# A change to a kernel

A Trainium2 kernel in raw Bass. Each change is traced through the code before it is run; then its result is given, and at the end why.

## The inputs

From the reference program:

~~~python
kernel_name = 'mk_seq_preln_d2_jaxref_r8_6e454f'
~~~

The reference program's inputs, by name, type and shape:

~~~text
L0_attn_x: float32 [8, 512, 128]
L0_attn_Wq: float32 [128, 128]
L0_attn_bq: float32 [128]
L0_attn_Wk: float32 [128, 128]
L0_attn_bk: float32 [128]
L0_attn_Wv: float32 [128, 128]
L0_attn_bv: float32 [128]
L0_attn_Wo: float32 [128, 128]
L0_attn_bo: float32 [128]
L0_attn_W1: float32 [128, 512]
L0_attn_b1: float32 [512]
L0_attn_W2: float32 [512, 128]
L0_attn_b2: float32 [128]
L0_attn_g1: float32 [128]
L0_attn_beta1: float32 [128]
L0_attn_g2: float32 [128]
L0_attn_beta2: float32 [128]
L0_ffn_Wr: float32 [128, 16]
L0_ffn_br: float32 [16]
L0_ffn_W1: float32 [16, 128, 512]
L0_ffn_b1: float32 [16, 512]
L0_ffn_W2: float32 [16, 512, 128]
L0_ffn_b2: float32 [16, 128]
L1_attn_w_qkv: float32 [384, 128]
L1_attn_b_qkv: float32 [384]
L1_attn_w1_write: float32 [64, 128]
L1_attn_w2_write: float32 [64, 128]
L1_attn_w1_read: float32 [64, 128]
L1_attn_w2_read: float32 [64, 128]
L1_attn_w_out: float32 [128, 128]
L1_attn_b_out: float32 [128]
L1_attn_decay_logits: float32 [16]
L1_attn_bias_scale: float32 [16]
L1_ffn_router_w: float32 [8, 128]
L1_ffn_w1: float32 [8, 512, 128]
L1_ffn_b1: float32 [8, 512]
L1_ffn_w2: float32 [8, 128, 512]
L1_ffn_b2: float32 [8, 128]
~~~

## The kernel

This version passes the check below. Parts that the changes do not touch are left out, as marked.

~~~python
from contextlib import ExitStack
import numpy as np
import concourse.bass as bass
from concourse import mybir
F32 = mybir.dt.float32
BF16 = mybir.dt.bfloat16
I32 = mybir.dt.int32
ALU = mybir.AluOpType
ACT = mybir.ActivationFunctionType
AX_X = mybir.AxisListType.X
P = 128
D = 128
B, S = 8, 512
T = S // P
H = 16
HD = D // H
# ... lines 17 to 19 left out
E0, E1 = 16, 8
EPS = 1e-5
PARTS = 3
PAIRS = PARTS * PARTS
STACK = PAIRS * HD
# ... lines 25 to 27 left out
CAP = TOK
ROW = D + 1
KR0 = STACK + 2
def sem(signal):
    return signal[0]
def per_turn(signal):
    return signal[1]
def turn(signal, i, n):
    return signal[0], i * signal[1] + (n + signal[2])
# ... lines 37 to 51 stand in the diff
def build(nc, ins, out):
    ctx = ExitStack()
    with ctx:
        def sb(name, shape, dt=F32):
            return ctx.enter_context(nc.sbuf_tensor(name, shape, dt))
        def dram(name, shape, dt):
            return nc.dram_tensor(name, shape, dt).ap()
        X = sb("X", [P, B * T, D])
# ... lines 60 to 63 left out
        XN = sb("XN", [P, T, D])
        YN = sb("YN", [P, T, D])
        YT = sb("YT", [P, S])
# ... lines 67 to 78 left out
        with ExitStack() as inner:
            W1 = inner.enter_context(nc.sbuf_tensor("L0_W1", [P, E0, F + FC + D], F32))
            W2 = inner.enter_context(nc.sbuf_tensor("L0_W2", [P, E0, FC, D], F32))
            route = Route(nc, inner, common, "L0", E0)
# ... lines 83 to 86 left out
def load_inputs(nc, ins, c):
    loaded, made = c["loaded"], c["made"]
# ... lines 89 to 96 stand in the diff
            pool.memset(c["half"][:, :], -0.5)
            pool.memset(c["eps"][:, :], EPS)
            pool.wait_ge(made, 1)
            pool.affine_select(out=c["ident"][:, :], in_=c["ident"][:, :], compare_op=ALU.not_equal, fill=1.0,
                               base=0, pattern=[[-1, P]], channel_multiplier=1)
def spread(rows):
    return rows[:, :].unsqueeze(1).to_broadcast([rows.shape[0], H, S])
# ... lines 104 to 106 left out
def norm_measure(dve, c, norm, i, j, src):
    if j > 0:
        dve.wait_ge(*turn(norm["out"], i, j * T))
    for t in range(T):
        dve.bn_stats(c["stat"][:, t, :], src(t)).then_inc(sem(norm["stats"]), 1)
    dve.wait_ge(*turn(norm["stats"], i, (j + 1) * T))
    dve.memset(c["pad"][:, :], 0.0)
    for t in range(T):
        dve.bn_aggr(c["mv"][:, t, :], c["stat"][:, t, :]).then_inc(sem(norm["mean"]), 1)
def norm_root(pool, c, norm, i, j):
    pool.wait_ge(*turn(norm["mean"], i, (j + 1) * T))
    pool.tensor_tensor(c["ve"][:, :], c["mv"][:, :, 1], c["eps"][:, :], ALU.add).then_inc(sem(norm["eps_added"]), 1)
    pool.wait_ge(*turn(norm["eps_added"], i, j + 1))
    pool.tensor_tensor(c["rstd"][:, :], c["ve"][:, :], c["half"][:, :], ALU.pow).then_inc(sem(norm["rstd"]), 1)
# ... lines 121 to 130 left out
def stack_left(sp, stack, parts_d, signal, first):
    _, n, columns = stack.shape
    src = parts_d.rearrange("a (d h) s -> (a d) (h s)", h=H)[:, first * columns:(first + n) * columns]
    sp.dma_start(stack, src.unsqueeze(1).to_broadcast([src.shape[0], PARTS, n * columns])).then_inc(sem(signal), 16)
def stack_right(sp, stack, parts_d, signal, first):
    rows, n, columns = stack.shape
# ... lines 137 to 140 left out
class Route:
    def __init__(self, nc, ctx, c, tag, E):
        def sb(name, shape, dt=F32):
            return ctx.enter_context(nc.sbuf_tensor(f"{tag}_{name}", shape, dt))
# ... lines 145 to 178 left out
        self.x_d = nc.dram_tensor(f"{tag}_xd", [E * CAP, ROW], F32).ap()
        self.y_d = nc.dram_tensor(f"{tag}_yd", [CH * TOK + (self.NT + E) * P, D], F32).ap()
# ... lines 181 to 186 left out
        self.MADE = 12
        self.n = 0
    def signals(self, sig):
# ... lines 190 to 195 left out
    def constants(self, pool, made):
        exact = dict(allow_small_or_imprecise_dtypes=True)
        E = self.E
        pool.iota(self.desc[:, :, :], pattern=[[0, T], [-1, E]], base=E, channel_multiplier=0, **exact).then_inc(made, 1)
        pool.iota(self.dest[:, :, :], pattern=[[P, NG], [TOK, CH]], base=0, channel_multiplier=1).then_inc(made, 1)
        pool.iota(self.origin[:, :], pattern=[[CAP, E]], base=0, channel_multiplier=0, **exact).then_inc(made, 1)
        pool.iota(self.cursor[:, :], pattern=[[CAP, E]], base=0, channel_multiplier=0, **exact).then_inc(made, 1)
        pool.iota(self.column[:, 0:1], pattern=[[0, 1]], base=0, channel_multiplier=1, **exact).then_inc(made, 1)
        pool.iota(self.column[:, 1:2], pattern=[[0, 1]], base=0, channel_multiplier=P, **exact).then_inc(made, 1)
        pool.iota(self.spare[:, :], pattern=[[P, self.NT]], base=CH * TOK, channel_multiplier=1, **exact).then_inc(made, 1)
        pool.memset(self.tiles[:, :, 0:E], 0.0).then_inc(made, 1)
        pool.memset(self.ones[:, :], 1.0).then_inc(made, 1)
        pool.memset(self.ones32[:, :], 1.0).then_inc(made, 1)
        pool.memset(self.tri[:, :], 1.0).then_inc(made, 1)
        pool.wait_ge(made, 11)
        pool.affine_select(out=self.tri[:, :], in_=self.tri[:, :], compare_op=ALU.is_gt, fill=0.0,
                           base=0, pattern=[[1, P]], channel_multiplier=-1).then_inc(made, 1)
    def blank(self, pool, rows, made):
        pool.memset(rows[:, :, 0:D], 0.0).then_inc(made, 1)
        pool.iota(rows[:, :, D:ROW].bitcast(I32), pattern=[[P, self.E], [0, 1]], base=CH * TOK + self.NT * P,
                  channel_multiplier=1).then_inc(made, 1)
# ... lines 217 to 230 left out
    def scale(self, dve, i, ts, opening=False):
        if ts[0] == 0:
            dve.wait_ge(*turn(self.rooted, i, 1))
            dve.wait_ge(*turn(self.turned, i, 0))
            if not opening:
                dve.wait_ge(*turn((self.put, 16 * CH * T, 0), i, 0))
            dve.tensor_copy(self.XN[:, :, :, D:ROW].rearrange("p t k o -> p t (k o)").bitcast(I32),
                            self.dest[:, bass.ds(i * T, T), :]).then_inc(sem(self.scaled), 1)
        for t in ts:
            dve.tensor_scalar(self.XN[:, t, :, 0:D], over(self.tile_of(i, t), 1, CH), self.mv[:, t, 0:1],
                              self.rstd[:, t:t + 1], ALU.subtract, ALU.mult).then_inc(sem(self.scaled), 1)
# ... lines 242 to 342 left out
def layer0_attention(nc, ins, c, r, expert_w1, expert_w2):
    with ExitStack() as ctx:
        def sb(name, shape, dt=F32):
            return ctx.enter_context(nc.sbuf_tensor(f"a_{name}", shape, dt))
        signals, flags = [], []
        def sig(name, per=1, start=1):
            signals.append((ctx.enter_context(nc.semaphore(f"a_{name}")), per, start))
            return signals[-1]
        def flag(name):
            flags.append(ctx.enter_context(nc.semaphore(f"a_{name}")))
            return flags[-1]
        NQ = H // QUAD
# ... lines 355 to 357 left out
        BANKS = 3
        LOGITS = H * T
        X, XN, YN, YT, ident = c["X"], c["XN"], c["YN"], c["YT"], c["ident"]
        W = sb("W", [P, 6, D])
        W1 = sb("W1", [P, F])
        W2 = sb("W2", [P, FC, D])
        cols = sb("cols", [P, 8])
        b1c = sb("b1c", [P, FC])
        bv = sb("bv", [P, D])
        bo = sb("bo", [P, D])
        b2 = sb("b2", [P, D])
        rope = sb("rope", [P, 4, S])
        rot = sb("rot", [P, 2, 2, S])
        part = sb("part", [P, 2, PARTS, S], BF16)
# ... lines 372 to 374 left out
        KS = w1_rows[0:KR0, half_row:2 * half_row].bitcast(BF16).rearrange("p (h s) -> p h s", h=H)
        w2_rows = expert_w2[:, :, :, :].rearrange("p e f d -> p (e f d)")
        blank = w2_rows[:, 0:E0 * ROW].rearrange("p (e c) -> p e c", e=E0)
        one = sb("one", [2, S], BF16)
# ... lines 379 to 399 left out
        FB = [ctx.enter_context(nc.psum_tensor(f"a_F{n}", [P, S], F32)) for n in range(BANKS)]
        PC = ctx.enter_context(nc.psum_tensor("a_PC", [P, S], F32))
# ... lines 402 to 408 stand in the diff
        valued, vdone, vplaced = sig("valued"), sig("vdone"), sig("vplaced")
# ... lines 410 to 415 left out
        summed, high, rest, mid, low = (sig(name, 2) for name in ("summed", "high", "rest", "mid", "low"))
# ... lines 417 to 426 left out
        r_made, blanked, cleared = flag("r_made"), flag("blanked"), flag("cleared")
# ... lines 428 to 440 left out
        readers = {"turned": (yT, lambda n: 1), "projected": (lifted, lambda n: n + 1), "v": (vdone, lambda n: 1),
# ... lines 442 to 445 left out
        def order_of(tail, n1, n2, routed, before):
            uses = [use for u in range(UNITS) for use in pieces(u, tail, n1, n2, routed)]
# ... lines 448 to 454 stand in the diff
        def turns(eng, run):
# ... lines 456 to 462 left out
        closing = dict(zip(LAST, [("ffn", -2, 1)] + LAST))
# ... lines 464 to 467 left out
        def ahead(i, g, u, n1):
            k, n = 1 + (u + AHEAD) // UQ, (u + AHEAD) % UQ
            if not has_quad(g, k, n1):
# ... lines 471 to 498 stand in the diff
                for g in range(NQ):
                    sp.wait_ge(*turn(stacked[g], n, 0))
                    hold()
                for z, (parts_d, stored) in enumerate(((q_d, q_stored), (k_d, k_stored))):
                    sp.wait_ge(*turn(low, n, z + 1))
                    store_parts_of(sp, parts_d, part[:, z], 0, 0, S, stored)
# ... lines 505 to 507 left out
            def stack(n, g):
                hs = slice(QUAD * g, QUAD * g + QUAD)
                stack_left(sp, QS[0:STACK, hs, :], q_d, stacked[g], QUAD * g)
                stack_right(sp, KS[0:STACK, hs, :], k_d, stacked[g], QUAD * g)
# ... lines 512 to 514 left out
            def stack_max(i, g):
                sp.wait_ge(*turn(mset, i, g + 1))
                for n in range(2):
# ... lines 518 to 525 stand in the diff
                if n1:
                    store_parts(i + 1)
                    quad_scored(i, 0)
                    stack(i + 1, 0)
                for g in range(1, NQ):
                    if has_quad(g, 1, n1):
                        stack_max(*next_quad(i, g))
                    if n1:
                        quad_scored(i, g)
                        stack(i + 1, g)
# ... lines 536 to 540 left out
            sp.dma_start(expert_w1[:, :, F + FC:], ins["L0_b2"].partition_broadcast(P)).then_inc(loads, 16)
            sp.dma_start(expert_w1[:, :, F:F + FC], ins["L0_b1"]).then_inc(loads, 16)
            for n in range(4):
                es = slice(n * E0 // 4, (n + 1) * E0 // 4)
                sp.dma_start(expert_w1[:, es, 0:F], ins["L0_w1"][:, es, :]).then_inc(loads, 16)
            sp.wait_ge(*turn(pv, B - 1, 2 * NQ))
            for n in range(4):
                es = slice(n * E0 // 4, (n + 1) * E0 // 4)
# ... lines 549 to 575 stand in the diff
                                   ).then_inc(sem(biased), 1)
            def bias_more(i):
# ... lines 578 to 580 left out
            def add_up(i):
                pool.wait_ge(*turn(summed_up, i, 1))
# ... lines 583 to 605 stand in the diff
                if n2:
                    norm_root(pool, c, norm, i + 2, 0)
                    bias_tokens(i + 2)
                    norm_root(pool, c, norm, i + 2, 1)
                if routed:
                    r.put_rows(pool, i - 2)
# ... lines 612 to 618 stand in the diff
            norm_root(pool, tail_c, tail_norm, B - 1, 0)
            bias_more(B - 1)
            r.put_rows(pool, B - 2)
            add_up(B - 1)
            r.root(pool, B - 1)
            r.put_rows(pool, B - 1)
# ... lines 625 to 632 stand in the diff
                    act.wait_ge(*turn(turned, b, 1))
                    act.wait_ge(*turn(valued, b, 0))
                    act.activation(YT[:, :], PC[:, :], ACT.Identity, scale=cols[:, 4:5], bias=cols[:, 5:6]
                                   ).then_inc(sem(yT), 1)
                elif kind == "projected":
                    act.wait_ge(*turn(projected, b, n + 1))
                    act.wait_ge(*turn(low, b, 0))
                    act.activation(rot[:, n // 2, n % 2, :], PC[:, :], ACT.Identity, bias=cols[:, n:n + 1]
                                   ).then_inc(sem(lifted), 1)
                elif kind == "at":
                    act.wait_ge(*turn(at_turned, b, 1))
                    act.activation(ATT[:, :], PC[:, :], ACT.Copy).then_inc(sem(attT), 1)
# ... lines 645 to 650 left out
                elif kind == "hidden":
                    act.wait_ge(*turn(hidden, b, n + 1))
                    act.wait_ge(*turn(ffn, b, 0))
                    act.activation(hT[:, n, :], PC[:, :], ACT.Relu, bias=b1c[:, n:n + 1]).then_inc(sem(relu), 1)
            def high_part(z, b):
                act.wait_ge(*turn(summed, b, z + 1))
                act.wait_ge(*turn((q_stored, k_stored)[z], b, 0))
                act.activation(part[:, z, 0, :], rot[:, z, 0, :], ACT.Copy).then_inc(sem(high), 1)
            def middle_part(z, b):
                act.wait_ge(*turn(rest, b, z + 1))
                act.activation(part[:, z, 1, :], rot[:, z, 1, :], ACT.Copy).then_inc(sem(mid), 1)
            def minus_max(i, g):
                act.wait_ge(*turn(mturned, i, g + 1))
                act.wait_ge(*turn(mstacked, i, 32 * (g - 1)))
                act.activation(less[:, g % 2, :], TB[0:2 * QUAD, :], ACT.Copy).then_inc(sem(mset), 1)
            def copy_values(i, g):
                act.wait_ge(*turn(pv, i, 2 * g + 2))
                act.wait_ge(*turn(pvturned, i, g))
                act.activation(pvs[:, :], PV[:, :], ACT.Copy).then_inc(sem(pvcopied), 1)
            def place_values(i):
                act.wait_ge(*turn(vdone, i, 1))
                act.wait_ge(*turn(pv, i, 0))
# ... lines 673 to 685 stand in the diff
                    for j in range(UQ):
                        u = UQ * g + j
                        for kk in range(2):
                            act.wait_ge(*turn(scored, i, 2 * u + kk + 1))
                            act.wait_ge(*turn(pv, i, 2 * g - 1 + j // QUAD))
                            act.activation(PT[:, j, kk, :], ST[:, kk, :], ACT.Exp).then_inc(sem(exped), 1)
                        if j == 5 and has_quad(g, 1, n1):
                            minus_max(*next_quad(i, g))
                        for use in pieces(u, tail, n1, n2, routed):
                            evacuate(use, i)
# ... lines 696 to 710 left out
            act.wait_ge(cleared, 16)
            turns(act, run)
            copy_values(B - 1, NQ - 1)
            for use in LAST:
                evacuate(use, B)
                if use[0] == "r_logits":
                    r.exponentials(act, B + use[1])
        @block.vector
        def _(dve):
            dve.memset(V[:, :, :, :], 0.0).then_inc(vmade, 1)
# ... lines 721 to 729 stand in the diff
                return lambda t: tile_of(X, i, t)
            def measure(i, j):
                norm_measure(dve, c, norm, i, j, (lambda t: XN[:, t, :]) if j else x_tile(i))
            def scale(i, j):
                if j:
                    dve.wait_ge(*turn(turned, i, 0))
                    norm_scale(dve, c, norm, i, j, lambda t: YN[:, t, :], lambda t: XN[:, t, :])
                else:
# ... lines 738 to 744 stand in the diff
                                  ALU.add).then_inc(sem(vdone), 1)
            def residual(i):
# ... lines 747 to 749 left out
                dve.tensor_tensor(XA[:, :, :], PC[:, :].rearrange("p (t d) -> p t d", d=D),
# ... lines 751 to 766 left out
            def maximum(i, n):
                h, t = n // T, n % T
                dve.wait_ge(*turn(filled, i, n + 1))
                dve.tensor_reduce(M[:, t, h:h + 1], FB[n % BANKS][:, :], AX_X, ALU.max).then_inc(sem(maxed), 1)
            def part_max(i, g):
# ... lines 772 to 776 left out
                dve.scalar_tensor_tensor(parted[:, :, QUAD:], m, -1.0, parted[:, :, 0:QUAD], ALU.mult,
                                         ALU.subtract).then_inc(sem(mlow), 1)
            def attend(i, g):
                dve.wait_ge(*turn(pvturned, i, g + 1))
                heads = TB[:, :].rearrange("p (t j e) -> p t j e", t=T, e=32)
                dve.reciprocal(rec[:, :, :], heads[:, :, :, HD]).then_inc(sem(inv), 1)
                dve.wait_ge(*turn(inv, i, g + 1))
# ... lines 784 to 795 stand in the diff
            for n in range(2 * UQ, 2 * UQ + 2 * AHEAD):
# ... lines 797 to 844 left out
            for part_of in "bcd":
                r.choose(dve, B - 2, part_of, PC)
            tail_scale(B - 1)
            for part_of in "efgh":
                r.choose(dve, B - 2, part_of, PC)
            sum_up(B - 1)
            route_measure(B - 1)
            r.scale(dve, B - 1, range(0, T))
            for part_of in "abcdefgh":
# ... lines 854 to 867 stand in the diff
                    norm_wait(pe, norm, b, 1)
                    front(prev, use, i)
                    for t in range(T):
                        last = pe.transpose(PC[:, t * P:(t + 1) * P], YN[:, t, :], ident[:, :])
                    last.then_inc(sem(turned), 1)
                elif kind == "projected":
                    if n == 0:
                        pe.wait_ge(*turn(yT, b, 1))
                    front(prev, use, i)
                    pe.matmul(PC[:, :], W[:, n, :], YT[:, :], start=True, stop=True).then_inc(sem(projected), 1)
# ... lines 878 to 942 left out
            def values(i, g, kt):
                if kt % 2 == 0:
                    pe.wait_ge(*turn(exped, i, 2 * UQ * g + UQ * (kt // 2 + 1)))
                if kt == 0:
                    pe.wait_ge(*turn(vplaced, i, 1))
                    pe.wait_ge(*turn(pvcopied, i, g))
                for j in range(QUAD):
                    last = pe.matmul(PV[32 * j:32 * j + 32, :], V[:, kt, QUAD * g + j, :],
                                     PT[:, QUAD * (kt // 2) + j, kt % 2, :], start=(kt == 0), stop=(kt == T - 1))
                if kt % 2:
                    last.then_inc(sem(pv), 1)
            def turn_values(i, g):
                pe.wait_ge(*turn(pvcopied, i, g + 1))
                pe.wait_ge(*turn(attn, i, g))
                for t in range(T):
                    last = pe.transpose(TB[:, t * P:(t + 1) * P], pvs[:, t * P:(t + 1) * P], ident[:, :])
                last.then_inc(sem(pvturned), 1)
            def scores(i, g, j):
# ... lines 961 to 963 left out
                for kk in range(2):
                    kt = 2 * w + kk
# ... lines 966 to 975 stand in the diff
            for n in range(2 * UQ, 2 * UQ + 2 * AHEAD):
# ... lines 977 to 1014 left out
def layer1_attention(nc, ins, c):
    with ExitStack() as ctx:
        def sb(name, shape, dt=F32):
            return ctx.enter_context(nc.sbuf_tensor(f"c_{name}", shape, dt))
        signals, flags = [], []
        def sig(name, per=1, start=1):
            signals.append((ctx.enter_context(nc.semaphore(f"c_{name}")), per, start))
            return signals[-1]
        def flag(name):
            flags.append(ctx.enter_context(nc.semaphore(f"c_{name}")))
            return flags[-1]
        NQ = H // QUAD
# ... lines 1027 to 1029 left out
        BUFFERS = 4
        X, XN, ident = c["X"], c["XN"], c["ident"]
# ... lines 1032 to 1035 left out
        cols = sb("cols", [P, 2])
        qcol = sb("qcol", [P, 1])
        bv = sb("bv", [P, D])
        bo = sb("bo", [P, D])
# ... lines 1040 to 1049 left out
        part = sb("part", [P, BUFFERS, PARTS, S], BF16)
# ... lines 1051 to 1058 left out
        KS = sb("KS", [P, H, S], BF16)
# ... lines 1060 to 1086 left out
        INC = ctx.enter_context(nc.psum_tensor("c_INC", [P, S], F32))
        DIAG = ctx.enter_context(nc.psum_tensor("c_DIAG", [P, S], F32))
        PAST31 = ctx.enter_context(nc.psum_tensor("c_PAST31", [P, S], F32))
        PAST2 = ctx.enter_context(nc.psum_tensor("c_PAST2", [P, S], F32))
        ST = ctx.enter_context(nc.psum_tensor("c_ST", [P, 2, S], F32))
        PV = ctx.enter_context(nc.psum_tensor("c_PV", [P, S], F32))
        TB = ctx.enter_context(nc.psum_tensor("c_TB", [P, S], F32))
# ... lines 1094 to 1096 left out
        weights, made, table_made, made2 = flag("weights"), flag("made"), flag("table_made"), flag("made2")
        norm = norm_signals(sig, 1)
        turned, xT = sig("turned"), sig("xT")
        made_qk, projected = sig("made_qk", 2), sig("projected", 2)
        high, mid, rest, low = sig("high", 2), sig("mid", 2), sig("rest", 2), sig("low", 2)
        valued, vdone, vplaced = sig("valued"), sig("vdone"), sig("vplaced")
        pointed, points = sig("pointed", 8), sig("points", 8)
        product, crossed, squared = sig("product", 4), sig("crossed", 2), sig("squared", 2)
        summed, root, unit = sig("summed", 4), sig("root", 4), sig("unit", 2)
# ... lines 1106 to 1142 left out
        OPEN = ([("turned", 1, 0)] + [("points", 1, n) for n in range(8)] + [("qk", 1, 0), ("qk", 1, 1), ("v", 1, 0)]
                + [("line", 1, n) for n in range(5)])
        NEXT = [use for p in range(SPOTS * NQ) for use in pieces(p, False, False, True)]
        ROOMS = [PV, INC, DIAG, PAST31, PAST2, TB, ST[:, 0, :], ST[:, 1, :]]
        opening = dict(zip(OPEN, [None] * len(ROOMS) + OPEN))
        opening.update(zip(NEXT, [OPEN[-1]] + NEXT))
        bank_of = {use: ROOMS[k % len(ROOMS)] for k, use in enumerate(OPEN)}
# ... lines 1150 to 1161 left out
        block = ctx.enter_context(nc.Block())
        @block.sync
        def _(sp):
# ... lines 1165 to 1257 left out
            for g in range(NQ):
                sp.wait_ge(*turn(iced[g], B, 0))
                hold()
                sp.wait_ge(*turn(stacked[g], B, 0))
# ... lines 1262 to 1268 stand in the diff
            pool.iota(ramp[:, 0:P], pattern=[[-1, P]], base=0, channel_multiplier=1,
                      allow_small_or_imprecise_dtypes=True).then_inc(made, 1)
# ... lines 1271 to 1306 left out
            def prep(i, first=False):
# ... lines 1308 to 1341 left out
                def line_low(n):
                    width = PIECES[n][2]
                    pool.wait_ge(*turn(lmid, i, n + 1))
                    pool.tensor_tensor(part[0:LINES, IN[n], 2, 0:width], rem[0:LINES, n % 2, 0:width],
                                       part[0:LINES, IN[n], 1, 0:width], ALU.subtract).then_inc(sem(lthird), 1)
# ... lines 1347 to 1359 left out
            bias_tokens(B - 2)
# ... lines 1361 to 1366 stand in the diff
                act.activation(dec[:, 2, :], dec[:, 1, :], ACT.Exp, scale=-1.0).then_inc(table_made, 1)
                act.wait_ge(table_made, 2)
# ... lines 1369 to 1371 left out
            def fill_table(h):
                act.activation(table_of_decays[:, h, :], ramp[:, 0:P], ACT.Exp, scale=dec[:, 3, h:h + 1]).then_inc(table_made, 1)
            def evacuate(use, i, PV=PV):
                kind, batch, n = use
                b = i + batch
                if kind == "turned":
                    act.wait_ge(*turn(turned, b, 1))
                    act.wait_ge(*turn(valued, b, 0))
                    act.activation(XT[:, 1:S + 1], PV[:, :], ACT.Copy).then_inc(sem(xT), 1)
# ... lines 1381 to 1473 left out
        def _(dve):
# ... lines 1475 to 1495 left out
            def measure(i):
                norm_measure(dve, c, norm, i, 0, lambda t: x_tile(i, t))
            def scale(i):
                dve.wait_ge(*turn(turned, i, 0))
                norm_scale(dve, c, norm, i, 0, lambda t: XN[:, t, :], lambda t: x_tile(i, t))
# ... lines 1501 to 1535 left out
            def values(i, PV=PV):
                dve.wait_ge(*turn(valued, i, 1))
                dve.wait_ge(*turn(vplaced, i, 0))
                dve.tensor_tensor(fresh[:, :, :], PV[:, :].rearrange("p (t d) -> p t d", d=D), over(bv[:, :], 1, T),
                                  ALU.add).then_inc(sem(vdone), 1)
# ... lines 1541 to 1596 left out
            def run(i, tail, n1, n2, prev):
                for g in range(NQ):
# ... lines 1599 to 1604 left out
                    for j in range(1, QUAD):
# ... lines 1606 to 1616 left out
                        if (g, j) == (2, 1) and n2:
                            scale(i + 2)
# ... lines 1619 to 1627 left out
            add_tokens(B - 1)
# ... lines 1629 to 1634 stand in the diff
                    pe.wait_ge(*turn(readers[kind][0], i + batch, readers[kind][1](n)))
            def piece(use, i, prev, PV=PV):
                kind, batch, n = use
                b = i + batch
                if kind == "turned":
                    norm_wait(pe, norm, b, 0)
                    front(prev, use, i)
                    for t in range(T):
                        last = pe.transpose(PV[:, t * P:(t + 1) * P], XN[:, t, :], ident[:, :])
# ... lines 1644 to 1750 left out
            def values(i, g, kt, prev):
                if kt == 0:
                    pe.wait_ge(*turn(exped, i, UQ * g + QUAD))
                    if g == 0:
                        pe.wait_ge(*turn(vplaced, i, 1))
                    front(prev, ("pv", 0, g), i)
                if kt == 2:
                    pe.wait_ge(*turn(exped, i, UQ * (g + 1)))
                for j in range(QUAD):
                    if kt == 0:
                        src = PT[:, j, 0, :]
                    elif kt == 1:
                        src = PT[:, j, 1, 0:3 * P]
                    elif kt == 2:
                        src = PT[:, QUAD, j // 2, (j % 2) * 2 * P:(j % 2 + 1) * 2 * P]
                    else:
                        src = PT[:, j, 1, 3 * P:4 * P]
                    last = pe.matmul(PV[32 * j:32 * j + 32, kt * P:S], V[:, kt, QUAD * g + j, :], src,
                                     start=(kt == 0), stop=(kt == T - 1), skip_group_check=True)
                if kt == T - 1:
                    last.then_inc(sem(pv), 1)
# ... lines 1772 to 1820 left out
def expert_tiles(nc, ins, c, r, W1, W2, out):
    tag, E, first, NT = r.tag, r.E, r.first, r.NT
    func = ACT.Relu if first else ACT.Gelu
    with ExitStack() as ctx:
        def sb(name, shape, dt=F32):
            return ctx.enter_context(nc.sbuf_tensor(f"{tag}_{name}", shape, dt))
        flags = []
        def flag(name):
            flags.append(ctx.enter_context(nc.semaphore(f"{tag}_{name}")))
            return flags[-1]
# ... lines 1831 to 1835 left out
        X, ident = c["X"], c["ident"]
# ... lines 1837 to 1853 left out
        x_d, y_d = r.x_d, r.y_d
# ... lines 1855 to 1857 left out
        listed, listed_t, listing, spread = flag("listed"), flag("listed_t"), flag("listing"), flag("spread")
# ... lines 1859 to 1868 left out
        block = ctx.enter_context(nc.Block())
        @block.sync
        def _(sp):
# ... lines 1872 to 1882 left out
            rows = out.rearrange("(n p) d -> p n d", p=P)
# ... lines 1884 to 1901 left out
        def _(pool):
            for n in range(NT):
                pool.wait_ge(di_set, n + 1)
                pool.wait_ge(y_set, n + 1)
                pool.indirect_dma_start(y_d, bass.IndirectOffsetOnAxis(di[:, n % YB:n % YB + 1], 0),
                                        ys[:, n % YB, :], None).then_inc(scattered[n % YB], 16)
        @block.scalar
        def _(act):
            for n in range(NT):
                after(act, y, n - 1)
                for f in range(FC):
                    if f % 2 == 0:
                        act.wait_ge(hidden, 2 * n + f // 2 + 1)
                    if f == 0:
                        act.wait_ge(w1_set, n + 1)
                    act.activation(hT[:, n % 2, f, :], PS[2 + 2 * (n % 2) + f // 2][:, (f % 2) * P:(f % 2 + 1) * P],
                                   func, bias=W1s[:, n % WB, F + f:F + f + 1]).then_inc(acted, 1)
        @block.vector
        def _(dve):
            done = [0]
# ... lines 1922 to 2005 left out
        def _(pe):
# ... lines 2007 to 2044 left out
def experts(nc, ins, c, tag, E, out):
    first = tag == "L0"
    func = ACT.Relu if first else ACT.Gelu
    with ExitStack() as ctx:
# ... lines 2049 to 2051 left out
        def flag(name):
            flags.append(ctx.enter_context(nc.semaphore(f"{tag}_{name}")))
            return flags[-1]
# ... lines 2055 to 2065 left out
        X, ident = c["X"], c["ident"]
# ... lines 2067 to 2113 left out
        x_d = nc.dram_tensor(f"{tag}_xd", [E * CAP, ROW], F32).ap()
        y_d = nc.dram_tensor(f"{tag}_yd", [CH * TOK + (NT + E) * P, D], F32).ap()
        PS = [ctx.enter_context(nc.psum_tensor(f"{tag}_P{n}", [P, S], F32)) for n in range(8)]
        loads, wr_loaded, made, cleared = flag("loads"), flag("wr_loaded"), flag("made"), flag("cleared")
# ... lines 2118 to 2123 left out
        listed, listed_t, listing, spread = flag("listed"), flag("listed_t"), flag("listing"), flag("spread")
# ... lines 2125 to 2131 left out
        MADE = 13
# ... lines 2133 to 2135 left out
        block = ctx.enter_context(nc.Block())
        @block.sync
        def _(sp):
# ... lines 2139 to 2226 left out
        def _(act):
            def copy_tokens(i):
                act.wait_ge(turned, i + 1)
                after(act, logits, i - RB + 1)
                act.activation(XT[:, i % RB, :], PS[i % RB][:, :], ACT.Copy).then_inc(copied, 1)
            def exponentials(i):
                act.wait_ge(shifted, i + 1)
                if first:
                    act.activation(ex[:, i % RB, :, :], work[:, :, :], ACT.Exp).then_inc(exped, 1)
                else:
                    act.activation(ex[:, i % RB, :, 0], red[:, 2, :], ACT.Exp).then_inc(exped, 1)
            copy_tokens(0)
            for i in range(B):
                if i + 1 < B:
                    copy_tokens(i + 1)
                exponentials(i)
            for n in range(NT):
                after(act, y, n - 1)
                for f in range(FC):
                    if f % 2 == 0:
                        act.wait_ge(hidden, 2 * n + f // 2 + 1)
                    if f == 0:
                        act.wait_ge(w1_set, n + 1)
                    act.activation(hT[:, n % 2, f, :], PS[2 + 2 * (n % 2) + f // 2][:, (f % 2) * P:(f % 2 + 1) * P],
                                   func, bias=W1s[:, n % WB, F + f:F + f + 1]).then_inc(acted, 1)
# ... lines 2252 to 2258 left out
            def measure(i):
                after(dve, mean, T * i)
                after(dve, scaled, T * (i - RB + 1))
                for t in range(T):
                    dve.bn_stats(stat[:, t, :], X[:, i * T + t, :]).then_inc(stats, 1)
                dve.wait_ge(stats, T * (i + 1))
                dve.memset(c["pad"][:, :], 0.0)
                for t in range(T):
                    dve.bn_aggr(mv[:, i % RB, t, :], stat[:, t, :]).then_inc(mean, 1)
            def scale(i):
                dve.wait_ge(rooted, i + 1)
                if i >= XB:
                    dve.wait_ge(turned, i - XB + 1)
                    dve.wait_ge(put[i % XB], 16 * CH * T * (i // XB))
                else:
                    dve.wait_ge(made, 5)
                for t in range(T):
                    dve.tensor_scalar(XN[:, i % XB, t, :, 0:D], over(X[:, i * T + t, :], 1, CH),
                                      mv[:, i % RB, t, 0:1], rstd[:, i % RB, t:t + 1], ALU.subtract, ALU.mult
                                      ).then_inc(scaled, 1)
                dve.tensor_copy(XN[:, i % XB, :, :, D:ROW].rearrange("p t k o -> p t (k o)").bitcast(I32), dest[:, i * T:(i + 1) * T, :]).then_inc(tagged, 1)
# ... lines 2280 to 2507 left out
    scale = f(1.0) / np.sqrt(f(HD))
# ... lines 2509 to 2558 left out
    ins = {n: nc.dram_tensor(f"in_{n}", a.shape, _mybir.dt.from_np(a.dtype), kind="ExternalInput").ap()
           for n, a in laid.items()}
# ... lines 2561 to 2564 left out
~~~

## The check

Each version is built for the chip and then run in the instruction-level simulator with its race detector on. The run must end, and the outputs must be finite and agree with the reference within bounds. A version can fail by a data race, a semaphore race, a deadlock, NaN or inf, wrong values, a read of memory that it has not written, or a refusal by the build. The simulator fills memory that was never written with NaN and refuses most reads of bytes that still belong to an earlier tile.

## Change 1, to the kernel above

~~~diff
--- before.py
+++ after.py
@@ -37,15 +37,31 @@
 def over(ap, axis, n):
     shape = list(ap.shape)
     return ap.unsqueeze(axis).to_broadcast(shape[:axis] + [n] + shape[axis:])
-def prime(pool, signals):
+def prime(eng, signals):
     for s in signals:
-        pool.sem_inc(sem(s), s[2])
+        eng.sem_inc(sem(s), s[2])
 def clear(nc, semaphores):
     with nc.Block() as block:
         @block.gpsimd
         def _(pool):
-            for s in semaphores:
+            for s in semaphores[0::5]:
                 pool.sem_clear(s)
+        @block.scalar
+        def _(act):
+            for s in semaphores[1::5]:
+                act.sem_clear(s)
+        @block.vector
+        def _(dve):
+            for s in semaphores[2::5]:
+                dve.sem_clear(s)
+        @block.tensor
+        def _(pe):
+            for s in semaphores[3::5]:
+                pe.sem_clear(s)
+        @block.sync
+        def _(sp):
+            for s in semaphores[4::5]:
+                sp.sem_clear(s)
 def widen(ap, n):
     k = len(ap.shape)
     return ap.unsqueeze(k).to_broadcast(list(ap.shape) + [n])
@@ -89,8 +105,9 @@
     with nc.Block() as block:
         @block.sync
         def _(sp):
-            sp.dma_start(c["X"][:, :, :], ins["x"].rearrange("(n p) d -> p n d", p=P)).then_inc(loaded, 16)
-            sp.wait_ge(loaded, 16)
+            rows = ins["x"].rearrange("(n p) d -> p n d", p=P)
+            for n in range(2):
+                sp.dma_start(c["X"][:, n * T:(n + 1) * T, :], rows[:, n * T:(n + 1) * T, :]).then_inc(loaded, 16)
         @block.gpsimd
         def _(pool):
             pool.memset(c["ident"][:, :], 0.0).then_inc(made, 1)
@@ -402,7 +419,9 @@
         ST = ctx.enter_context(nc.psum_tensor("a_ST", [P, 2, S], F32))
         PV = ctx.enter_context(nc.psum_tensor("a_PV", [P, S], F32))
         TB = ctx.enter_context(nc.psum_tensor("a_TB", [P, S], F32))
+        firsts, roped_in = flag("firsts"), flag("roped_in")
         weights, const, vmade = flag("weights"), flag("const"), flag("vmade")
+        loaded = c["loaded"]
         norm, tail_norm = norm_signals(sig, 2), norm_signals(lambda name, per: sig("t" + name, per), 1)
         turned, yT = sig("turned"), sig("yT")
         projected, lifted, spun = sig("projected", 4), sig("lifted", 4), sig("spun", 4)
@@ -448,7 +467,9 @@
             return dict(zip(uses, [before] + uses))
         FIRST = [("turned", 1, 0)] + [("projected", 1, n) for n in range(4)] + [("v", 1, 0)]
         SECOND = [use for u in range(UNITS) for use in pieces(u, False, False, True, False)]
-        opening = dict(zip(FIRST + SECOND, [None] + FIRST + SECOND))
+        ROOMS = [PC, PV, TB, ST[:, 0, :], ST[:, 1, :]] + [FB[n][:, :] for n in range(BANKS)]
+        opening = dict(zip(FIRST + SECOND, [None] * len(ROOMS) + FIRST + SECOND))
+        bank_of = {use: ROOMS[k % len(ROOMS)] for k, use in enumerate(FIRST + SECOND)}
         LAST = [("r_turned", -2, 0), ("at", -1, 0), ("r_logits", -2, 0), ("wo", -1, 0), ("z", -1, 0)]
         LAST += [("hidden", -1, n) for n in range(FC)] + [("r_ranked", -2, 0), ("ffn", -1, 0), ("ffn", -1, 1)]
         LAST += [(kind, -1, 0) for kind in ("r_turned", "r_logits", "r_ranked")]
@@ -471,28 +492,47 @@
                 return None
             b, q = next_quad(i, g, k)
             return b, [(UQ * q + n) * 2, (UQ * q + n) * 2 + 1]
-        block_weights = 16 * 17
+        block_weights, FIRSTS = 16 * 9, 8
+        def spin(eng, i, z):
+            for n in (2 * z, 2 * z + 1):
+                eng.wait_ge(*turn(lifted, i, n + 1))
+                eng.tensor_tensor(rot[:, z, n % 2, :], rot[:, z, n % 2, :], rope[:, n, :], ALU.mult
+                                   ).then_inc(sem(spun), 1)
+            eng.wait_ge(*turn(spun, i, 2 * z + 2))
+            eng.tensor_tensor(rot[:, z, 0, :], rot[:, z, 0, :], rot[:, z, 1, :], ALU.add
+                               ).then_inc(sem(summed), 1)
+        def rest_of(eng, i, z):
+            eng.wait_ge(*turn(high, i, z + 1))
+            eng.tensor_tensor(rot[:, z, 1, :], rot[:, z, 0, :], part[:, z, 0, :], ALU.subtract
+                               ).then_inc(sem(rest), 1)
+        def low_of(eng, i, z):
+            eng.wait_ge(*turn(mid, i, z + 1))
+            eng.tensor_tensor(part[:, z, 2, :], rot[:, z, 1, :], part[:, z, 1, :], ALU.subtract
+                               ).then_inc(sem(low), 1)
         ctx.callback(clear, nc, [sem(s) for s in signals] + flags)
         block = ctx.enter_context(nc.Block())
         @block.sync
         def _(sp):
-            for n, name in enumerate(["Wq", "Wqs", "Wk", "Wks", "Wv", "Wo"]):
-                sp.dma_start(W[:, n, :], ins[name]).then_inc(weights, 16)
+            sp.dma_start(cols[:, :], ins["acols"]).then_inc(firsts, 16)
+            for n, name in enumerate(["Wq", "Wqs", "Wk", "Wks"]):
+                sp.dma_start(W[:, n, :], ins[name]).then_inc(firsts, 16)
+            sp.dma_start(bo[:, :], ins["bo"].partition_broadcast(P)).then_inc(firsts, 16)
+            sp.dma_start(rope[:, :, :], ins["rope"].rearrange("c p s -> p c s")).then_inc(roped_in, 16)
+            sp.dma_start(W[:, 4, :], ins["Wv"]).then_inc(firsts, 16)
+            sp.dma_start(bv[:, :], ins["bv"].partition_broadcast(P)).then_inc(firsts, 16)
+            sp.wait_ge(const, 1)
+            sp.dma_start(KS[STACK:KR0, :, :], spread(one)).then_inc(weights, 16)
+            rows = ins["x"].rearrange("(n p) d -> p n d", p=P)
+            sp.dma_start(X[:, 2 * T:, :], rows[:, 2 * T:, :]).then_inc(weights, 16)
+            sp.dma_start(W[:, 5, :], ins["Wo"]).then_inc(weights, 16)
             sp.dma_start(W1[:, :], ins["aW1"]).then_inc(weights, 16)
             sp.dma_start(W2[:, :, :], ins["aW2"].rearrange("(c p) d -> p c d", p=P)).then_inc(weights, 16)
-            sp.dma_start(cols[:, :], ins["acols"]).then_inc(weights, 16)
             sp.dma_start(b1c[:, :], ins["ab1"]).then_inc(weights, 16)
-            sp.dma_start(rope[:, :, :], ins["rope"].rearrange("c p s -> p c s")).then_inc(weights, 16)
-            sp.dma_start(bv[:, :], ins["bv"].partition_broadcast(P)).then_inc(weights, 16)
-            sp.dma_start(bo[:, :], ins["bo"].partition_broadcast(P)).then_inc(weights, 16)
             sp.dma_start(b2[:, :], ins["ab2"].partition_broadcast(P)).then_inc(weights, 16)
             sp.dma_start(r.wr[:, :], ins["L0_wr"]).then_inc(weights, 16)
             sp.dma_start(r.br[:, :], ins["L0_br"].partition_broadcast(P)).then_inc(weights, 16)
-            sp.wait_ge(blanked, 2)
-            sp.dma_start(r.x_d.rearrange("(e r) c -> r e c", e=E0)[0:P], blank).then_inc(cleared, 16)
-            sp.wait_ge(const, 1)
-            sp.dma_start(KS[STACK:KR0, :, :], spread(one)).then_inc(weights, 16)
-            sp.wait_ge(weights, block_weights)
+            sp.wait_ge(firsts, 16 * FIRSTS)
+            sp.wait_ge(roped_in, 16)
             def hold():
                 sp.sem_inc(sem(passed), 1)
             def store_parts(n):
@@ -518,8 +558,12 @@
                     sp.dma_start(QS[STACK + n:STACK + n + 1, QUAD * g:QUAD * g + QUAD, :],
                                  less[QUAD * n:QUAD * n + QUAD, g % 2, :]).then_inc(sem(mstacked), 16)
             store_parts(0)
-            for g in range(NQ):
+            stack(0, 0)
+            sp.wait_ge(blanked, 2)
+            sp.dma_start(r.x_d.rearrange("(e r) c -> r e c", e=E0)[0:P], blank).then_inc(cleared, 16)
+            for g in range(1, NQ):
                 stack(0, g)
+            sp.wait_ge(weights, block_weights)
             stack_max(0, 0)
             def run(i, tail, n1, n2, routed, prev):
                 stack_max(i, 1)
@@ -549,27 +593,8 @@
                 sp.dma_start(expert_w2[:, es, :, :], ins["L0_w2"][:, es, :, :]).then_inc(loads, 16)
         @block.gpsimd
         def _(pool):
-            prime(pool, signals)
+            prime(pool, signals[0::3])
             pool.memset(one[:, :], 1.0).then_inc(const, 1)
-            r.blank(pool, blank, blanked)
-            r.constants(pool, r_made)
-            pool.wait_ge(weights, block_weights)
-            def spin(i, z):
-                for n in (2 * z, 2 * z + 1):
-                    pool.wait_ge(*turn(lifted, i, n + 1))
-                    pool.tensor_tensor(rot[:, z, n % 2, :], rot[:, z, n % 2, :], rope[:, n, :], ALU.mult
-                                       ).then_inc(sem(spun), 1)
-                pool.wait_ge(*turn(spun, i, 2 * z + 2))
-                pool.tensor_tensor(rot[:, z, 0, :], rot[:, z, 0, :], rot[:, z, 1, :], ALU.add
-                                   ).then_inc(sem(summed), 1)
-            def rest_of(i, z):
-                pool.wait_ge(*turn(high, i, z + 1))
-                pool.tensor_tensor(rot[:, z, 1, :], rot[:, z, 0, :], part[:, z, 0, :], ALU.subtract
-                                   ).then_inc(sem(rest), 1)
-            def low_of(i, z):
-                pool.wait_ge(*turn(mid, i, z + 1))
-                pool.tensor_tensor(part[:, z, 2, :], rot[:, z, 1, :], part[:, z, 1, :], ALU.subtract
-                                   ).then_inc(sem(low), 1)
             def bias_tokens(i):
                 norm_wait(pool, norm, i, 0)
                 pool.tensor_tensor(XB[:, bass.ds(i * T, T), :], XN[:, :, :], over(bo[:, :], 1, T), ALU.add
@@ -583,23 +608,23 @@
                 xb = X[:, bass.ds(i * T, T), :]
                 pool.tensor_tensor(xb, xb, XC[:, :, :], ALU.add).then_inc(sem(added), 1)
             norm_root(pool, c, norm, 0, 0)
+            norm_root(pool, c, norm, 0, 1)
+            pool.wait_ge(firsts, 16 * FIRSTS)
             bias_tokens(0)
-            norm_root(pool, c, norm, 0, 1)
-            for z in range(2):
-                spin(0, z)
-                rest_of(0, z)
-                low_of(0, z)
             norm_root(pool, c, norm, 1, 0)
+            r.blank(pool, blank, blanked)
+            r.constants(pool, r_made)
             bias_tokens(1)
             norm_root(pool, c, norm, 1, 1)
-            spin(1, 0)
+            pool.wait_ge(roped_in, 16)
+            pool.wait_ge(weights, block_weights)
             def run(i, tail, n1, n2, routed, prev):
                 if n1:
-                    rest_of(i + 1, 0)
-                    spin(i + 1, 1)
-                    low_of(i + 1, 0)
-                    rest_of(i + 1, 1)
-                    low_of(i + 1, 1)
+                    rest_of(pool, i + 1, 0)
+                    spin(pool, i + 1, 1)
+                    low_of(pool, i + 1, 0)
+                    rest_of(pool, i + 1, 1)
+                    low_of(pool, i + 1, 1)
                 if tail:
                     norm_root(pool, tail_c, tail_norm, i - 1, 0)
                     bias_more(i - 1)
@@ -612,7 +637,7 @@
                 if tail:
                     add_up(i - 1)
                 if n2:
-                    spin(i + 2, 0)
+                    spin(pool, i + 2, 0)
                 if tail:
                     r.root(pool, i - 1)
             turns(pool, run)
@@ -625,8 +650,9 @@
             pool.wait_ge(*turn(added, B, 0))
         @block.scalar
         def _(act):
-            act.wait_ge(weights, block_weights)
-            def evacuate(use, i):
+            prime(act, signals[1::3])
+            act.wait_ge(firsts, 16 * FIRSTS)
+            def evacuate(use, i, PC=PC):
                 kind, batch, n = use
                 b = i + batch
                 if kind == "turned":
@@ -673,13 +699,15 @@
                 act.activation(V[:, :, :, 0:HD], fresh[:, :, :].rearrange("p t (h d) -> p t h d", d=HD), ACT.Copy
                                ).then_inc(sem(vplaced), 1)
             for use in FIRST:
-                evacuate(use, -1)
+                evacuate(use, -1, bank_of[use])
             for z in range(2):
                 high_part(z, 0)
+            for z in range(2):
                 middle_part(z, 0)
             for use in SECOND:
-                evacuate(use, -1)
+                evacuate(use, -1, bank_of[use])
             high_part(0, 1)
+            act.wait_ge(weights, block_weights)
             minus_max(0, 0)
             def run(i, tail, n1, n2, routed, prev):
                 for g in range(NQ):
@@ -721,9 +749,8 @@
             dve.tensor_copy(identb[:, :], ident[:, :]).then_inc(vmade, 1)
             dve.wait_ge(vmade, 2)
             dve.memset(V[:, :, :, HD:HD + 1], 1.0).then_inc(vmade, 1)
-            dve.wait_ge(weights, block_weights)
+            dve.wait_ge(loaded, 32)
             dve.wait_ge(vmade, 3)
-            dve.wait_ge(r_made, r.MADE)
             def tile_of(rows, i, t):
                 return rows[:, bass.ds(i * T + t, 1), :].rearrange("p a d -> p (a d)")
             def x_tile(i):
@@ -738,7 +765,7 @@
                     dve.wait_ge(*turn(biased, i, 0))
                     norm_scale(dve, c, norm, i, j, lambda t: XN[:, t, :], x_tile(i))
                     norm_wait(dve, norm, i, 0)
-            def values(i):
+            def values(i, PC=PC):
                 dve.wait_ge(*turn(valued, i, 1))
                 dve.wait_ge(*turn(vplaced, i, 0))
                 dve.tensor_tensor(fresh[:, :, :], PC[:, :].rearrange("p (t d) -> p t d", d=D), over(bv[:, :], 1, T),
@@ -784,12 +811,25 @@
                 dve.wait_ge(*turn(at_turned, i, 0))
                 dve.tensor_tensor(AT[:, :, 32 * g:32 * g + 32].rearrange("p t (j e) -> p t j e", e=HD),
                                   heads[:, :, :, 0:HD], widen(rec[:, :, :], HD), ALU.mult).then_inc(sem(attn), 1)
-            for i in range(2):
-                for j in range(2):
-                    measure(i, j)
-                    scale(i, j)
-                if i == 0:
-                    values(0)
+            for j in range(2):
+                measure(0, j)
+                scale(0, j)
+            measure(1, 0)
+            scale(1, 0)
+            dve.wait_ge(roped_in, 16)
+            for z in range(2):
+                spin(dve, 0, z)
+            for z in range(2):
+                rest_of(dve, 0, z)
+            for z in range(2):
+                low_of(dve, 0, z)
+            dve.wait_ge(firsts, 16 * FIRSTS)
+            values(0, bank_of[("v", 1, 0)])
+            measure(1, 1)
+            scale(1, 1)
+            spin(dve, 1, 0)
+            dve.wait_ge(r_made, r.MADE)
+            dve.wait_ge(weights, block_weights)
             for n in range(2 * UQ):
                 maximum(0, n)
             part_max(0, 0)
@@ -854,14 +894,14 @@
                 r.choose(dve, B - 1, part_of, PC)
         @block.tensor
         def _(pe):
-            pe.wait_ge(weights, block_weights)
+            prime(pe, signals[2::3])
+            pe.wait_ge(firsts, 16 * FIRSTS)
             pe.wait_ge(vmade, 3)
-            pe.wait_ge(r_made, r.MADE)
             def front(prev, use, i):
                 if prev[use]:
                     kind, batch, n = prev[use]
                     pe.wait_ge(*turn(readers[kind][0], i + batch, readers[kind][1](n)))
-            def piece(use, i, prev):
+            def piece(use, i, prev, PC=PC):
                 kind, batch, n = use
                 b = i + batch
                 if kind == "turned":
@@ -966,10 +1006,12 @@
                     pe.wait_ge(*turn(exped, i, 2 * (UQ * g + j) + kk - 1))
                     pe.matmul(ST[:, kk, :], KS[0:KR0, h, kt * P:(kt + 1) * P], QS[0:KR0, h, :],
                               start=True, stop=True).then_inc(sem(scored), 1)
-            for use in FIRST:
-                piece(use, -1, opening)
-            for use in SECOND:
-                piece(use, -1, opening)
+            for use in FIRST + SECOND:
+                piece(use, -1, opening, bank_of[use])
+            for done in (turn(yT, 1, 1), turn(lifted, 1, len(SECOND) - 1), turn(vdone, 0, 1)):
+                pe.wait_ge(*done)
+            pe.wait_ge(weights, block_weights)
+            pe.wait_ge(r_made, r.MADE)
             for n in range(2 * UQ):
                 logits(0, n)
             turn_max(0, 0)
@@ -1262,7 +1304,7 @@
                 hold()
         @block.gpsimd
         def _(pool):
-            prime(pool, signals)
+            prime(pool, signals[0::3])
             norm_root(pool, c, norm, 0, 0)
             pool.memset(identb[:, :], 0.0).then_inc(made, 1)
             pool.memset(mask[:, :], 0.0).then_inc(made, 1)
@@ -1361,6 +1403,7 @@
             bias_tokens(B - 1)
         @block.scalar
         def _(act):
+            prime(act, signals[1::3])
             def start_table():
                 act.wait_ge(weights, 16 * NW)
                 act.wait_ge(table_made, 1)
@@ -1629,6 +1672,7 @@
             dve.wait_ge(*turn(added, B, 0))
         @block.tensor
         def _(pe):
+            prime(pe, signals[2::3])
             def front(prev, use, i):
                 if prev[use]:
                     kind, batch, n = prev[use]
~~~

### Trace

1. Hunks in order:
- `prime` takes any engine. `clear` deals semaphores over five engines.
- `load_inputs`: two DMAs fill `X[:, 0:2T]`, with no wait inside the block.
- New flags `firsts`, `roped_in`; `loaded` is taken from `c`.
- `ROOMS` holds eight PSUM banks for the opening, with `bank_of` and a new `opening`.
- `spin`, `rest_of`, `low_of` take an engine; `block_weights` is 144 and `FIRSTS` is 8.
- sync queue: loads regrouped, `X[:, 2T:]` added, the blank DMA moved after `stack(0, 0)`.
- gpsimd: primes a third, calls `norm_root(0,1)` before `bias_tokens(0)`, makes blank and constants later.
- scalar: primes a third, evacuates from `bank_of`, runs both highs and then both middles.
- vector: takes the batch 0 rotary work and `spin(1,0)`; `values(0)` moves after the batch 0 rotary work.
- tensor: primes a third, uses `bank_of`, adds three drain waits.
- layer 1: `prime` is split over three engines.

2. DMA counts. `firsts`: cols, four W, bo, Wv, bv = 8, and the wait is 16*8 = 128. `roped_in`: one DMA, wait 16. `weights`: KS ones row, X rest, Wo, W1, W2, b1c, b2, wr, br = 9, and 16*9 = 144. `loaded`: two DMAs, wait 32. Every such wait asks for the full total, so no partial completion can meet it.

3. Who reads the bytes? Cols and W0 to W4 are read by scalar and tensor after `firsts`; bv by `values(0)` after `firsts`; bo by `bias_tokens(0)` after gpsimd's `firsts` wait; rope by vector after `roped_in` and by gpsimd after its own `roped_in` wait. W5, aW1, aW2, b1c, b2, wr and br are used in `run`, behind each engine's `block_weights` wait. X batches 0 and 1 are read by vector after `loaded` 32; batches 2 and up after 144. The gpsimd touches batch 0 only after norm outputs that vector made. Closed.

4. The first block may end with the X loads in flight. Are those bytes guarded? The first printed X reader is `measure(0, 0)`, behind `dve.wait_ge(loaded, 32)`. The late X DMA covers `2T:`, disjoint from `0:2T`.

5. Split priming. Could a wait be met by real increments in place of the prime? `stats`: T increments, then a wait for T+1, which needs the prime. `mean` is the same. `eps_added`: one increment, wait 2. `projected` and `lifted` now run ahead: the tensor engine may post four `projected` while scalar waits for 2. The prime is either scalar's own, tensor's own, or gpsimd's; gpsimd's precedes its rstd increments, which the tensor transposes depend on. For `lifted`, read on vector: a gpsimd prime precedes the rstd vector waited for, a tensor prime precedes `projected`, a scalar prime precedes scalar's own evacuation. Waits at (0, 0), such as `low`, `turned`, `biased`, ask for the start value alone, and their first real increment depends on the waiter. Closed for the printed signals. In layer 1 the tensor pieces likewise follow gpsimd's norm and scalar's `xT`, each after that engine's prime; many of those waits are left out.

6. Clears. Each engine clears in a separate block after the attention block. The previous version relied on the same block boundaries to order gpsimd's clears with every engine's waits. Slices 0::5 to 4::5 cover each semaphore once. `firsts` and `roped_in` are fully waited for before the end, so no late DMA increment meets a clear.

7. Banks. FIRST has six uses: turned to PC, projected 0..3 to PV, TB, ST0, ST1, v to FB0. The drain wait `turn(lifted, 1, len(SECOND) - 1)` and `spin(1,0)` fit SECOND = turned, projected 0, projected 1, projected 2; `pieces` is left out. Then turned goes to FB1, projected 0 to FB2, projected 1 to PC, projected 2 to PV. `opening` gives eight Nones, and use 8 gets FIRST[0], whose reader is `yT` of batch 0, the reader of PC. Indices match at trips 0, 5 and 8. Even with a longer list, k and k-8 share both room and predecessor.

8. Reuse after the opening. `logits` writes FB banks. FB0 was read by `vdone` of batch 0, FB1 by `yT` of batch 1, FB2 and PC by `lifted` of batch 1. The three new waits ask for exactly these; `lifted` 4+3+1 = 8 also covers PV, TB and both ST banks through scalar's order. The default argument `PC=PC` keeps later calls on PC. `ST[:, 0, :]` and `ST[:, 1, :]` are each 512 fp32, one 2 KiB bank. PSUM operands go only to scalar, vector and tensor, as the Trainium skill's PSUM page permits.

9. Rotary on vector. `spin(0,0)` waits `lifted` 2 and 3, posts `spun` twice, waits 3, adds and posts `summed`. z=1 waits `lifted` 4 and 5, `spun` 5. Scalar runs high 0, high 1, then middle 0, middle 1; vector runs rest 0, rest 1, low 0, low 1. Does rest 0 wait for something behind middle? It waits for `high` 2, already posted. Middle z waits for `rest`, low z waits for `mid`. No cycle. Each read of the engine's own result stands behind `spun`, `high` or `mid`. All operands start at partition 0, so the vector hang over different start quadrants does not arise.

10. Hand-over to gpsimd. Scalar's SECOND projected waits `turn(low, 1, 0)` = 3, both lows done, so rot is free. Vector then runs `spin(1,0)`, scalar `high_part(0, 1)`, and gpsimd's first `rest_of(pool, 1, 0)` waits for that high, so increments of `spun`, `summed`, `rest` and `low` by gpsimd all follow vector's. The next spun wait, in `spin(pool,1,1)`, is 4+4+1 = 9: prime 1, four, two, two. Exact.

11. Norm order. gpsimd: root(0,0), root(0,1), `firsts`, bias(0), root(1,0). Vector: measure and scale 0,0; 0,1; 1,0. `scale(1,0)` waits `turn(biased, 1, 0)`, so bias(0) has read XN before it is overwritten. Root(1,0) needs `mean` of (1,0), issued before that biased wait, so no cycle. Could root(1,0) overwrite rstd while `norm_scale(0,1)` reads it? `values(0)` and its wait no longer stand between them. The order is the vector queue alone: the Trainium skill's VectorE page calls the queue strict FIFO, with a pipeline flush between operations, and root(1,0) waits for bn_aggr increments posted after four bn_stats, their completed `stats` wait and a memset. That is write after read through a later completion, not the stale read that page warns of. This closes, with slight doubt about the detector.

12. `scale(1,1)` waits `turned` of batch 0, posted early by tensor. Tensor's second `turned` waits for that scale. Scalar's YT overwrite waits `valued` of batch 0. Vector reaches `scale(1,1)` after low and `values(0)`, and neither needs batch 1.

13. Blank. The memset comes after root(1,0), and the sync queue waits `blanked` 2 after `stack(0, 0)`. Does gpsimd need the sync queue's later work? It needs `firsts`, `roped_in` and weights, all issued before. Could something written earlier alias `blank`? The layout of `expert_w2` is left out, but the old opening never waited for `cleared` before `act.wait_ge(cleared, 16)`, so early writers already had to be disjoint from the DMA's source. Scalar's wait still guards the users after it. `r_made` is waited for by vector and tensor before `logits` and `maximum`.

14. Weighing. No certain fault appears. The riskiest new access is the overwrite of the eight opening banks by `logits` and the runs, closed by the waits on `yT`, `lifted` and `vdone` before `pe.wait_ge(weights, block_weights)`. What doubt remains lies in the rstd overwrite and in unseen layer 1 waits against the split prime. The forecast is a pass.

Verdict before the run: it passes the check (chance of passing: 82 in 100).

### Result

The version passed the check. It also gave the right result on a Trainium2 chip.

## Why change 1 passed

A near version failed with a semaphore race:

~~~text
SemaphoreRace: SP (I-90) increments semaphore 113:loaded from 32 to 48 and is not ordered after DVE (I-3260)'s wait for it >= 32, which can be met by SP (I-52) (incremented it to 16), SP (I-53) (incremented it to 32) and also by SP (I-53) (incremented it to 32) and this update: on hardware the wait may pass after either.
~~~

From that version to this one:

~~~diff
--- before.py
+++ after.py
@@ -493,5 +493,5 @@
             b, q = next_quad(i, g, k)
             return b, [(UQ * q + n) * 2, (UQ * q + n) * 2 + 1]
-        block_weights, FIRSTS = 16 * 8, 8
+        block_weights, FIRSTS = 16 * 9, 8
         def spin(eng, i, z):
             for n in (2 * z, 2 * z + 1):
@@ -524,5 +524,5 @@
             sp.dma_start(KS[STACK:KR0, :, :], spread(one)).then_inc(weights, 16)
             rows = ins["x"].rearrange("(n p) d -> p n d", p=P)
-            sp.dma_start(X[:, 2 * T:, :], rows[:, 2 * T:, :]).then_inc(loaded, 16)
+            sp.dma_start(X[:, 2 * T:, :], rows[:, 2 * T:, :]).then_inc(weights, 16)
             sp.dma_start(W[:, 5, :], ins["Wo"]).then_inc(weights, 16)
             sp.dma_start(W1[:, :], ins["aW1"]).then_inc(weights, 16)
@@ -565,5 +565,4 @@
                 stack(0, g)
             sp.wait_ge(weights, block_weights)
-            sp.wait_ge(loaded, 48)
             stack_max(0, 0)
             def run(i, tail, n1, n2, routed, prev):
@@ -832,5 +831,4 @@
             dve.wait_ge(r_made, r.MADE)
             dve.wait_ge(weights, block_weights)
-            dve.wait_ge(loaded, 48)
             for n in range(2 * UQ):
                 maximum(0, n)
~~~

The risk is the opening read of X. Two DMAs fill `X[:, 0:2T]`, each adding 16 to `loaded`, and the load block no longer waits for them. The first printed reader, `measure(0, 0)`, stands behind `dve.wait_ge(loaded, 32)`. That wait is sound because 32 is everything `loaded` ever receives: the third X DMA, for `2 * T:`, counts on `weights`, whose nine DMAs make exactly 16*9 = 144.

The near version sent that third DMA to `loaded` and waited for 48 later. The message names it: SP (I-90) raises `loaded` from 32 to 48 and is not ordered after DVE (I-3260)'s wait for 32, so the first two DMAs or this one could help meet it. The later waits for 48 protect only later readers. The deciding rule is the message's: a later DMA's increment that a wait did not count must be ordered after the wait or after the increments that it counted. The Trainium skill's DMA page gives the hardware reason: a DMA's 16 increments come from engines that finish independently, so two DMAs in flight on one semaphore can pass a wait before the earlier one has fully landed. Stale X rows in the near version on a chip: not run.

The trace in hindsight. The forecast was right. Steps 2 and 4 decided it: `loaded` gets two DMAs and a wait for 32, and the late X DMA sits among the nine counted to 144. Step 2 gives the needed property, that each wait asks for the full total; step 4 names the reader behind the wait and, for the late DMA, checks only that its bytes are disjoint, and neither says that moving the third DMA to `loaded` would break the wait. Step 11 credits the strict FIFO queue to the VectorE page; the FIFO order stands on the TensorE and PSUM pages. The pass closes, for the checker, step 11's doubt about the `rstd` overwrite and step 14's about the split prime in layer 1. Step 5 on layer 1, step 7 on the length of SECOND and step 13 on what `blank` aliases leaned on left-out lines.

To carry over. When a load is split into DMAs that are waited for at different points, check for each semaphore that every DMA an early wait does not count is ordered after that wait or after the increments that it counts. Without such an order a later part of the same tensor needs another semaphore even where its bytes are disjoint.
